# A change to a kernel

A Trainium2 kernel in raw Bass. Each change is traced through the code before it is run; then its result is given, and at the end why.

## The inputs

From the reference program:

~~~python
kernel_name = 'mk_conv_preact_d2_conv_nchw512_6dc32e'
_drawn_inputs = setup_inputs
def setup_inputs(seed: int = 0):
    np.random.seed(seed)
    _w = jnp.asarray
    def _rec_inputs():
        import jax
        import jax.numpy as jnp
        _gk = jax.random.key(seed)
        x = -9.26e-05 + 0.9999 * jax.random.normal(jax.random.fold_in(_gk, 1), (32, 512, 48, 48), jnp.float32)
        return x
    x = _rec_inputs()
    def _L0_conv_setup():
        import jax, jax.numpy as jnp
        import numpy as np
        K = 3
        M = 4
        key = jax.random.key(seed)
        ks = jax.random.split(key, 10)
        N, C, H, W = (32, 512, 48, 48)
        Cm = C // M
        P = 512
        sc = 0.05
        x = jax.random.normal(ks[0], (N, C, H, W), jnp.float32)
        Wc = jax.random.normal(ks[1], (Cm, C), jnp.float32) * sc
        bc = jax.random.normal(ks[2], (Cm,), jnp.float32) * sc
        Wkk = jax.random.normal(ks[3], (K * K,), jnp.float32) * sc
        bkk = jax.random.normal(ks[4], (K * K,), jnp.float32) * sc
        Wck = jax.random.normal(ks[5], (Cm, 2), jnp.float32) * sc
        bck = jax.random.normal(ks[6], (Cm,), jnp.float32) * sc
        b_ad = jax.random.normal(ks[7], (Cm,), jnp.float32) * sc
        Wf = jax.random.normal(ks[8], (P, Cm), jnp.float32) * sc
        bf = jax.random.normal(ks[9], (P,), jnp.float32) * sc
        return {'x': x, 'Wc': Wc, 'bc': bc, 'Wkk': Wkk, 'bkk': bkk, 'Wck': Wck, 'bck': bck, 'b_ad': b_ad, 'Wf': Wf, 'bf': bf}
    _L0_conv_all = _L0_conv_setup()
    _L0_conv_in = {k: v for k, v in _L0_conv_all.items() if k in ('Wc', 'bc', 'Wkk', 'bkk', 'Wck', 'bck', 'b_ad', 'Wf', 'bf', )}
    del _L0_conv_all
    def _L1_conv_setup():
        import jax, jax.numpy as jnp
        import numpy as np
        key = jax.random.key(seed)
        k1, k2 = jax.random.split(key)
        B, Cin, Cout, K, H, W = (32, 16, 16, 3, 256, 256)
        x = jax.random.normal(k1, (1, B * Cin, H, W), dtype=jnp.float32)
        kernels = jax.random.normal(k2, (B * Cout, Cin, K, K), dtype=jnp.float32)
        return {'x': x, 'kernels': kernels, 'batch_size': B}
    _L1_conv_all = _L1_conv_setup()
    _L1_conv_in = {k: v for k, v in _L1_conv_all.items() if k in ('kernels', )}
    del _L1_conv_all
    return {
        "x": x,
        "L0_conv_Wc": _L0_conv_in["Wc"],
        "L0_conv_bc": _L0_conv_in["bc"],
        "L0_conv_Wkk": _L0_conv_in["Wkk"],
        "L0_conv_bkk": _L0_conv_in["bkk"],
        "L0_conv_Wck": _L0_conv_in["Wck"],
        "L0_conv_bck": _L0_conv_in["bck"],
        "L0_conv_b_ad": _L0_conv_in["b_ad"],
        "L0_conv_Wf": _L0_conv_in["Wf"],
        "L0_conv_bf": _L0_conv_in["bf"],
        "L1_conv_kernels": _L1_conv_in["kernels"],
    }
def setup_inputs(seed=0):
    import zlib
    import numpy as np
    out = dict(_drawn_inputs(seed))
    spreads = {}
    factors = {'L0_conv_bc': 8.0,
     'L0_conv_Wkk': 64.0,
     'L0_conv_bkk': 27.782,
     'L0_conv_b_ad': 44.279,
     'L0_conv_bf': 24.515}
    for name, (base, spread) in spreads.items():
        noise = np.random.default_rng([zlib.crc32(name.encode()), seed]).standard_normal(out[name].shape)
        drawn = base * np.exp(spread * noise) if base else spread * noise
        out[name] = jnp.asarray(drawn.astype(out[name].dtype))
    for name, factor in factors.items():
        out[name] = (out[name] * factor).astype(out[name].dtype)
    return out
~~~

## The kernel

This version passes the check below. Parts that the changes do not touch are left out, as marked.

~~~python
from contextlib import ExitStack
import concourse.bass as bass
from concourse import mybir
F32 = mybir.dt.float32
F32R = mybir.dt.float32r
F16 = mybir.dt.float16
ALU = mybir.AluOpType
ACT = mybir.ActivationFunctionType
AX = mybir.AxisListType
P = 128
N, C, H, W = 32, 512, 48, 48
Q = C // P
PX = H * W
CM = 128
TAPS = 9
GC = 16
GQ = P // GC
G = C // GC
OR_ = 6
IR = OR_ + 2
NB = H // OR_
M6 = OR_ * GC
BW = NB * W
SLOTS = H + 2
TILES = [(0, 10), (10, 10), (20, 10), (30, 10), (40, 8)]
NT = len(TILES)
MAXW = 480
UNITS = NT * Q
# ... lines 29 to 37 stand in the diff
    while r < r0 + rows:
        e = min(r0 + rows, (r // OR_ + 1) * OR_)
        out.append((r, e - r))
        r = e
    return out
PARTS = [row_parts(r0, rows) for r0, rows in TILES]
PART_SUM = [sum(len(p) for p in PARTS[:t]) for t in range(NT + 1)]
X1_OPS = Q * PART_SUM[NT]
def x1_count(t, c):
# ... lines 47 to 53 stand in the diff
    sc_w = scratch.rearrange("n (q p) s w -> n p q (s w)", q=Q)
    sc_r = scratch.rearrange("n (q j c) s w -> n q c j (s w)", q=Q, c=GC)
    with ExitStack() as ctx:
        def sb(name, shape, dt=F32):
            return ctx.enter_context(nc.sbuf_tensor(name, shape, dt))
        def bank(name):
            return ctx.enter_context(nc.psum_tensor(name, [P, 512], F32))
        def sem(name):
            return ctx.enter_context(nc.semaphore(name))
        xb = sb("xb", [P, Q, PX])
        x1b = sb("x1b", [P, Q, OR_, NB, W])
        mrow = sb("mrow", [P, Q, W])
        tb = sb("tb", [P, 3, GQ, NB, W])
        fh = sb("fh", [P, H + 2, W + 2], F32R)
        fl = sb("fl", [P, H + 2, W + 2], F32R)
# ... lines 69 to 75 stand in the diff
        dynl = sb("dynl", [P, TAPS, CM], F32R)
        dtmp = sb("dtmp", [P, TAPS, CM])
        wc = sb("wc", [P, Q, CM])
        wch = sb("wch", [P, Q, CM], F32R)
        wcl = sb("wcl", [P, Q, CM], F32R)
        wfh = sb("wfh", [P, C], F32R)
        wfl = sb("wfl", [P, C], F32R)
        rows = sb("rows", [P, 3, CM])
        ind = sb("ind", [P, GQ, GC])
# ... lines 85 to 88 left out
        bcc = sb("bcc", [P, 1])
        badc = sb("badc", [P, 1])
        bfc = sb("bfc", [P, Q])
        kk9 = sb("kk9", [P, 2, TAPS])
        eps = sb("eps", [P, 2])
        kout = sb("kout", [P, 4])
        bst = sb("bst", [P, Q, NT, 6])
        mv = sb("mv", [P, Q, 2])
        cent = sb("cent", [P, Q, TAPS + 1])
        mx = sb("mx", [P, Q, TAPS])
        negm = sb("negm", [P, Q])
        va = sb("va", [P, 6, Q])
        ggs = sb("ggs", [P, TAPS + 1])
        gk = sb("gk", [P, TAPS])
        sums = sb("sums", [P, Q, PART_SUM[NT]])
# ... lines 104 to 106 left out
        spread = sb("spread", [P, 2, Q, GQ])
        vt = sb("vt", [P, 5, G])
        s_t = sb("s_t", [P, G])
        b_t = sb("b_t", [P, G])
        pac = [bank(f"pac{i}") for i in range(C_BANKS)]
        pb = [bank(f"pb{i}") for i in range(2)]
        pd = [bank(f"pd{i}") for i in range(2)]
        ps = bank("ps")
        const_in = sem("const_in")
# ... lines 116 to 121 stand in the diff
        kmax_all = sem("kmax_all")
        kmax_part = sem("kmax_part")
        vec_const = sem("vec_const")
        dve_const = sem("dve_const")
        dve_prep = sem("dve_prep")
        dve_dyn = sem("dve_dyn")
# ... lines 128 to 133 stand in the diff
        sd_done = sem("sd_done")
        sd2_done = sem("sd2_done")
        negm_done = sem("negm_done")
# ... lines 137 to 146 left out
        b_mm = sem("b_mm")
        y_hi = sem("y_hi")
        y_lo = sem("y_lo")
        c_mm = sem("c_mm")
        x1_done = sem("x1_done")
# ... lines 152 to 157 left out
        def f32(ap):
            return ap.bitcast(F32)
        wcs = dtmp[:, 0:Q, :]
        stage = tb[:, :, :, :, :].rearrange("p a j b w -> p (a j b w)").rearrange("p (g m) -> p g m", m=M6)
# ... lines 162 to 167 stand in the diff
            if not isinstance(value, int) or value > 0:
                eng.wait_ge(semaphore, value)
        def images(eng, step):
            step(0, d=False)
            step(1)
            with eng.Fori(2, N - 1) as n:
                step(n)
            step(N - 1, more=False)
        block = ctx.enter_context(nc.Block())
# ... lines 177 to 185 stand in the diff
                dst = sc_w[n]
                src = x1b[:, :, :, :, :].rearrange("p q k b w -> p q (k b w)")
                sp.dma_start(dst[:, :, 0:BW], src[:, :, 0:BW]).then_inc(x1_out, 16)
                sp.dma_start(dst[:, :, BW:BW + W], mrow[:, :, :]).then_inc(x1_out, 16)
                sp.dma_start(dst[:, :, BW + W:5 * BW + W], src[:, :, BW:5 * BW]).then_inc(x1_out, 16)
                sp.dma_start(dst[:, :, 5 * BW + W:5 * BW + 2 * W], mrow[:, :, :]).then_inc(x1_out, 16)
                sp.dma_start(dst[:, :, 5 * BW + 2 * W:], src[:, :, 5 * BW:]).then_inc(x1_out, 16)
# ... lines 193 to 202 stand in the diff
                    sp.dma_start(t_slot(c)[k:k + GC].rearrange("c j b w -> c j (b w)"),
                                 sc_r[n, c, :, :, at:at + BW]).then_inc(t_in[c], 16)
# ... lines 205 to 224 stand in the diff
                             (rows[:, 2, :], bck.partition_broadcast(P)), (kk9[:, 0, :], wkk.partition_broadcast(P)),
                             (kk9[:, 1, :], bkk.partition_broadcast(P)), (bcc[:, :], bc.rearrange("(p a) -> p a", a=1)),
                             (badc[:, :], b_ad.rearrange("(p a) -> p a", a=1)), (bfc[:, :], bf),
                             (dtmp[0:1, Q, :], bc.rearrange("(a p) -> a p", a=1)),
                             (dtmp[32:33, Q, :], bc.rearrange("(a p) -> a p", a=1))):
                sp.dma_start(dst, src).then_inc(const_in, 16)
            sp.wait_ge(vec_const, 1)
            for p in range(IR):
                lo, hi = max(0, p - 2), min(OR_ - 1, p)
                k, at = partition_of(p), 2 - p + lo
                sp.dma_start(stage[k:k + GC, :, lo * GC:(hi + 1) * GC],
# ... lines 236 to 244 stand in the diff
        def _(pool):
            pool.memset(ind[:, :, :], 1.0 / GC).then_inc(pool_const, 1)
            pool.memset(ind8[:, :], 1.0).then_inc(pool_const, 1)
            pool.wait_ge(pool_const, 2)
            for n, (base, mult, step_) in enumerate(((0, 1, -GC), (GC - 1, -1, GC))):
                pool.affine_select(out=ind[:, :, :], in_=ind[:, :, :], compare_op=ALU.is_ge, fill=0.0, base=base,
                                   pattern=[[step_, GQ], [0, GC]], channel_multiplier=mult).then_inc(pool_const, 1)
                pool.affine_select(out=ind8[:, :], in_=ind8[:, :], compare_op=ALU.is_ge, fill=0.0, base=base,
                                   pattern=[[step_, GQ]], channel_multiplier=mult).then_inc(pool_const, 1)
# ... lines 254 to 256 left out
            def d_groups(n, groups):
                for g in groups:
                    pool.wait_ge(hl_hi, n * G + g + 1)
                    pool.tensor_tensor(hl[:, g % HL_RING, 1, :, 1:W + 1], un[:, g % U_RING], hl[:, g % HL_RING, 0, :, 1:W + 1],
                                       ALU.subtract).then_inc(hl_lo, 1)
# ... lines 262 to 267 left out
        def _(act):
            def d_groups(n, groups):
                for g in groups:
                    if g % GQ == 0:
                        act.wait_ge(t_in[g // GQ], (n + 1) * 16 * IR)
                    if g == 0:
                        act.wait_ge(st_done, n + 1)
                    reached(act, hl_lo, n * G + g - U_RING + 1)
                    act.activation(un[:, g % U_RING], t_slot(g // GQ)[:, g % GQ], ACT.Identity,
                                   bias=b_t[:, g:g + 1], scale=s_t[:, g:g + 1]).then_inc(u_done, 1)
                    act.wait_ge(u_done, n * G + g + 1)
                    reached(act, d_mm, n * G + g - HL_RING + 1)
                    act.activation(hl[:, g % HL_RING, 0, :, 1:W + 1], un[:, g % U_RING], ACT.Copy).then_inc(hl_hi, 1)
            def f_high(n, t):
                r0, nr = TILES[t]
                act.wait_ge(a_mm, n * UNITS + Q * (t + 1))
                if t == 0:
                    reached(act, b_mm, n * NT)
                act.activation(fh[:, r0 + 1:r0 + 1 + nr, 1:W + 1], pac[t % 2][:, 0:nr * W].rearrange("p (r w) -> p r w", w=W),
                               ACT.Relu).then_inc(f_hi, 1)
            def a_phase(n, d):
                for t, (r0, nr) in enumerate(TILES):
                    for c in range(Q):
                        i = t * Q + c
# ... lines 292 to 303 stand in the diff
                f_high(n, NT - 1)
            def y_high(n, t):
# ... lines 306 to 312 stand in the diff
                    act.wait_ge(nmean_done, n + 1)
                reached(act, sq_done, n * Q + c)
                act.activation(xs[:, :, :, :].rearrange("p a b m -> p (a b m)")[:, 0:PX], x1b[:, c].rearrange("p k b w -> p (k b w)"),
                               ACT.Square, bias=nmean[:, c:c + 1], accum_out=m2[:, c:c + 1]).then_inc(sq_done, 1)
            def root_first(n):
                act.wait_ge(stat_mm, 3 * n + 2)
                act.activation(va[:, 3, :], ps[:, 8:8 + Q], ACT.Sqrt, bias=eps[:, 0:1]).then_inc(sd_done, 1)
            def root_second(n):
                act.wait_ge(stat_mm2, 2 * n + 2)
                act.activation(vt[:, 0, :], ps[:, 96:96 + G], ACT.Sqrt, bias=eps[:, 1:2],
                               scale=XSCALE ** -2).then_inc(sd2_done, 1)
# ... lines 324 to 345 stand in the diff
            root_second(N - 1)
            d_groups(N - 1, range(G))
        @block.vector
        def _(vec):
            def chain(semaphore, n, per_image):
                count = [0]
                def go(ins):
                    count[0] += 1
                    assert count[0] <= per_image
                    ins.then_inc(semaphore, 1)
                    vec.wait_ge(semaphore, n * per_image + count[0])
                return go
            def constants():
                go = chain(dve_const, 0, 8)
# ... lines 360 to 378 left out
                vec.tensor_reduce(kout[:, 0:1], stage_flat, AX.X, ALU.max, apply_absolute_value=True).then_inc(kmax_part, 1)
                vec.wait_ge(kmax_all, 1)
                go(vec.tensor_scalar(kout[:, 3:4], kout[:, 1:2], 1e-30, 1.0 / WSCALE, ALU.max, ALU.mult))
                go(vec.reciprocal(kout[:, 0:1], kout[:, 3:4]))
                go(vec.tensor_scalar(kout[:, 2:3], kout[:, 3:4], 1.0 / XSCALE, None, ALU.mult))
                go(vec.tensor_scalar(kh_flat, stage_flat, kout[:, 0:1], None, ALU.mult))
                vec.scalar_tensor_tensor(out=kl_flat, in0=stage_flat, scalar=kout[:, 0:1], in1=kh_flat,
                                         op0=ALU.mult, op1=ALU.subtract).then_inc(vec_const, 2)
            def inverse_root(out_, sd, half_v, go):
                go(vec.reciprocal(out_, sd))
# ... lines 389 to 427 stand in the diff
                for c in range(Q):
                    ins = vec.tensor_scalar(wcs[:, c, :], wc[:, c, :], va[:, 5, c:c + 1], None, ALU.mult)
# ... lines 430 to 451 stand in the diff
            def x1_means(n):
                vec.wait_ge(x1_done, (n + 1) * X1_OPS)
                vec.tensor_reduce(vb[:, 0, :], sums[:, :, :], AX.X, ALU.add).then_inc(dve_stat, 1)
                vec.wait_ge(dve_stat, STAT_LINKS * n + 1)
                vec.tensor_scalar(nmean[:, :], vb[:, 0, :], -1.0 / PX, None, ALU.mult).then_inc(nmean_done, 1)
            def x1_group_means(n):
                vec.wait_ge(stat_mm2, 2 * n + 1)
                reached(vec, x1_out, n * 80)
                vec.tensor_scalar(mrow[:, :, :], ps[:, 32:32 + Q].unsqueeze(2).to_broadcast([P, Q, W]), -1.0, None,
                                  ALU.mult).then_inc(mrow_done, 1)
                vec.tensor_tensor(vb[:, 1, :], ps[:, 32:32 + Q], nmean[:, :], ALU.subtract).then_inc(dve_stat, 1)
                vec.wait_ge(dve_stat, STAT_LINKS * n + 2)
                vec.tensor_tensor(vb[:, 2, :], vb[:, 1, :], vb[:, 1, :], ALU.mult).then_inc(dve_stat, 1)
            def x1_variances(n):
                vec.wait_ge(sq_done, (n + 1) * Q)
                vec.wait_ge(dve_stat, STAT_LINKS * n + 3)
                vec.scalar_tensor_tensor(out=vb[:, 0, :], in0=m2[:, :], scalar=1.0 / PX, in1=vb[:, 2, :],
                                         op0=ALU.mult, op1=ALU.add).then_inc(dve_stat, 1)
                vec.wait_ge(dve_stat, STAT_LINKS * n + 4)
                mask = ind8[:, :].unsqueeze(1).to_broadcast([P, Q, GQ])
                vec.tensor_tensor(spread[:, 0], nmean[:, :].unsqueeze(2).to_broadcast([P, Q, GQ]), mask, ALU.mult)
                vec.tensor_tensor(spread[:, 1], vb[:, 0, :].unsqueeze(2).to_broadcast([P, Q, GQ]), mask,
                                  ALU.mult).then_inc(stat_ready2, 1)
            def x1_scales(n):
                vec.wait_ge(sd2_done, n + 1)
                vec.tensor_scalar(vt[:, 1, :], ps[:, 96:96 + G], -0.5 * XSCALE ** -2, -0.5 * EPS * XSCALE ** -2, ALU.mult,
                                  ALU.add).then_inc(dve_stat, 1)
                vec.wait_ge(dve_stat, STAT_LINKS * n + 5)
                at = [5]
                def go(ins):
                    at[0] += 1
                    ins.then_inc(dve_stat, 1)
                    vec.wait_ge(dve_stat, STAT_LINKS * n + at[0])
                reached(vec, u_done, n * G)
                go(inverse_root(s_t[:, :], vt[:, 0, :], vt[:, 1, :], go))
                vec.tensor_tensor(b_t[:, :], ps[:, 64:64 + G], s_t[:, :], ALU.mult).then_inc(st_done, 1)
                assert at[0] == STAT_LINKS
            def x_low(n, i):
                t, c = divmod(i, Q)
                r0, nr = TILES[t]
                vec.wait_ge(xs_hi, n * UNITS + i + 1)
                vec.scalar_tensor_tensor(out=xs[:, i % XS_RING, 1, 0:nr * W], in0=xb[:, c, r0 * W:(r0 + nr) * W],
                                         scalar=negm[:, c:c + 1], in1=f32(xs[:, i % XS_RING, 0, 0:nr * W]),
                                         op0=ALU.add, op1=ALU.subtract).then_inc(xs_lo, 1)
            def f_low(n, t):
                r0, nr = TILES[t]
                vec.wait_ge(f_hi, n * NT + t + 1)
                vec.scalar_tensor_tensor(out=fl[:, r0 + 1:r0 + 1 + nr, 1:W + 1],
                                         in0=pac[t % 2][:, 0:nr * W].rearrange("p (r w) -> p r w", w=W), scalar=0.0,
                                         in1=f32(fh[:, r0 + 1:r0 + 1 + nr, 1:W + 1]), op0=ALU.max,
                                         op1=ALU.subtract).then_inc(f_lo, 1)
# ... lines 503 to 525 stand in the diff
                vec.scalar_tensor_tensor(out=dst, in0=pd[g % 2][0:M6, 0:BW].rearrange("p (b w) -> p b w", w=W),
                                         scalar=kout[0:M6, 2:3], in1=dst, op0=ALU.mult, op1=ALU.add).then_inc(out_done, 1)
            def step(n, d=True, more=True):
                for t in range(NT):
                    for c in range(Q):
# ... lines 531 to 573 stand in the diff
        @block.tensor
        def _(pe):
            def three(acc, high_w, low_w, high_x, low_x, start, stop):
                pe.matmul(acc, high_w, high_x, start=start, stop=False)
                pe.matmul(acc, high_w, low_x, start=False, stop=False)
                return pe.matmul(acc, low_w, high_x, start=False, stop=stop)
            def a_tile(n, t):
                nr = TILES[t][1]
                if t >= 2:
                    pe.wait_ge(f_lo, n * NT + t - 1)
                acc = pac[t % 2][:, 0:nr * W]
                pe.matmul(acc.rearrange("p (r w) -> p r w", w=W), bmat[:, :], onesr[:, :].unsqueeze(1).to_broadcast([P, nr, W]),
                          start=True, stop=False)
                for c in range(Q):
                    i = t * Q + c
# ... lines 589 to 594 stand in the diff
                reached(pe, y_lo, n * NT + t - 1 if t >= 2 else n * NT)
                acc = pb[t % 2][:, 0:nr * W].rearrange("p (r w) -> p r w", w=W)
                for k in range(TAPS):
# ... lines 598 to 614 stand in the diff
                acc = pd[g % 2][0:M6, 0:BW].rearrange("p (b w) -> p b w", w=W)
                s = g % HL_RING
                for dx in range(3):
# ... lines 618 to 630 stand in the diff
            def x1_group_means(n):
                pe.wait_ge(nmean_done, n + 1)
                pe.matmul(ps[:, 32:32 + Q], ind_m, nmean[:, :], start=True, stop=True).then_inc(stat_mm2, 1)
            def x1_spread(n):
                pe.wait_ge(stat_ready2, n + 1)
                pe.matmul(ps[:, 64:64 + 2 * G], ones[:, :], spread[:, :, :, :].rearrange("p a q j -> p (a q j)"),
                          start=True, stop=True).then_inc(stat_mm2, 1)
            def step(n, d=True, more=True):
                pe.wait_ge(wc_done, n + 1)
# ... lines 640 to 671 stand in the diff
def kernel(x, L0_conv_Wc, L0_conv_bc, L0_conv_Wkk, L0_conv_bkk, L0_conv_Wck, L0_conv_bck, L0_conv_b_ad, L0_conv_Wf,
           L0_conv_bf, L1_conv_kernels):
# ... lines 674 to 700 left out
~~~

## The check

Each version is built for the chip and then run in the instruction-level simulator with its race detector on. The run must end, and the outputs must be finite and agree with the reference within bounds. A version can fail by a data race, a semaphore race, a deadlock, NaN or inf, wrong values, a read of memory that it has not written, or a refusal by the build. The simulator fills memory that was never written with NaN and refuses most reads of bytes that still belong to an earlier tile.

## Change 1, to the kernel above

~~~diff
--- before.py
+++ after.py
@@ -29,9 +29,16 @@
 EPS = 1e-5
 XSCALE = 256.0
 WSCALE = 8192.0
-XS_RING, HL_RING, U_RING = 3, 4, 2
+XS_RING, HL_RING, U_RING = 5, 4, 2
 C_BANKS = 3
+C_AFTER = (2, 4, 6, 8)
+D_FIRST = 7
 EARLY = 3
+AT_SUMS = (10, 12)
+AT_MEANS = 9
+AT_ROOT, AT_SCALED = 14, 13
+AT_SQUARES = (11, 16, 21, 26)
+AT_VARIANCES = 30
 PX_BLOCK = 16
 def row_parts(r0, rows):
     out, r = [], r0
@@ -47,7 +54,7 @@
     return Q * PART_SUM[t] + (c + 1) * len(PARTS[t])
 def partition_of(p):
     return GC * {0: 6, 7: 7}.get(p, p - 1)
-T_SLOT = [0, 1, 2, 0]
+T_SLOT = [0, 1, 0, 1]
 def build(nc, x, wct, bc, wkk, bkk, wck, bck, b_ad, wft, bf, kt, out):
     x_d = x.rearrange("n (q p) h w -> n p q (h w)", q=Q)
     scratch = nc.dram_tensor("x1_rows", (N, C, SLOTS, W), F32, kind="Internal").ap()
@@ -69,7 +76,6 @@
         k_h = sb("k_h", [P, G, 3, M6], F16)
         k_l = sb("k_l", [P, G, 3, M6], F16)
         xs = sb("xs", [P, XS_RING, 2, MAXW], F32R)
-        yp = sb("yp", [P, 2, 2, MAXW], F32R)
         hl = sb("hl", [P, HL_RING, 2, NB, W + 2], F16)
         un = sb("un", [P, U_RING, NB, W])
         dynh = sb("dynh", [P, TAPS, CM], F32R)
@@ -116,6 +122,7 @@
         kt_in = sem("kt_in")
         x_in = [sem(f"x_in{c}") for c in range(Q)]
         t_in = [sem(f"t_in{c}") for c in range(Q)]
+        staged = sem("staged")
         x1_out = sem("x1_out")
         stored = [sem(f"stored{c}") for c in range(Q)]
         pool_const = sem("pool_const")
@@ -128,6 +135,9 @@
         dve_stat = sem("dve_stat")
         prep_done = sem("prep_done")
         stat_ready = sem("stat_ready")
+        cent_done = sem("cent_done")
+        dyn_sum = sem("dyn_sum")
+        dyn_hi = sem("dyn_hi")
         stat_mm = sem("stat_mm")
         stat_mm2 = sem("stat_mm2")
         stat_ready2 = sem("stat_ready2")
@@ -162,6 +172,7 @@
         stage_flat = tb[:, :, :, :, :].rearrange("p a j b w -> p (a j b w)")
         kh_flat = k_h[:, :, :, :].rearrange("p g t m -> p (g t m)")
         kl_flat = k_l[:, :, :, :].rearrange("p g t m -> p (g t m)")
+        x_stage = stage_flat[:, 2 * GQ * BW:2 * GQ * BW + PX]
         def t_slot(c):
             return tb[:, T_SLOT[c], :, :, :]
         def reached(eng, semaphore, value):
@@ -177,9 +188,13 @@
         @block.sync
         def _(sp):
             def load_x(n):
-                reached(sp, x1_done, n * X1_OPS)
                 for c in range(Q):
+                    reached(sp, x1_done, (n - 1) * X1_OPS + x1_count(NT - 1, c) if not isinstance(n, int) or n else 0)
                     sp.dma_start(xb[:, c, :], x_d[n, :, c, :]).then_inc(x_in[c], 16)
+            def stage_x(n):
+                for c in range(Q):
+                    sp.wait_ge(prep_done, 2 * Q * n + 2 * c)
+                    sp.dma_start(x_stage, x_d[n, :, c, :]).then_inc(staged, 16)
             def write_x1(n):
                 sp.wait_ge(x1_done, (n + 1) * X1_OPS)
                 sp.wait_ge(mrow_done, n + 1)
@@ -193,10 +208,7 @@
             def load_t(n, c):
                 if c == 0:
                     sp.wait_ge(x1_out, (n + 1) * 80)
-                if c == 3:
-                    sp.wait_ge(stored[0], (n + 1) * 16)
-                else:
-                    reached(sp, stored[3 if c == 0 else c], n * 16)
+                reached(sp, stored[(c + 2) % Q], (n + 1 if c >= 2 else n) * 16)
                 for p in range(IR):
                     at = {0: 5 * BW + W, 1: 0, 6: 5 * BW + 2 * W, 7: W}.get(p, (p - 1) * BW + W)
                     k = partition_of(p)
@@ -205,20 +217,25 @@
             def store(n, c):
                 sp.wait_ge(out_done, n * G + (c + 1) * GQ)
                 sp.dma_start(out[n, c], t_slot(c)[0:M6].rearrange("p j b w -> p (j b w)")).then_inc(stored[c], 16)
-            def d_first(n):
-                for c in range(3):
-                    load_t(n, c)
+            def d_rest(n):
                 store(n, 0)
-                load_t(n, 3)
+                load_t(n, 2)
             def step(n, d=True, more=True):
                 if d:
-                    d_first(n - 1)
+                    load_t(n - 1, 1)
                 if more:
+                    stage_x(n + 1)
                     load_x(n + 1)
+                if d:
+                    d_rest(n - 1)
                 write_x1(n)
                 if d:
-                    for c in range(1, Q):
-                        store(n - 1, c)
+                    store(n - 1, 1)
+                    load_t(n - 1, 3)
+                    store(n - 1, 2)
+                load_t(n, 0)
+                if d:
+                    store(n - 1, 3)
             load_x(0)
             for dst, src in ((wc[:, :, :], wct), (dtmp[:, 0:4, :].rearrange("p a b -> p (a b)"), wft),
                              (rows[:, 0, :], wck[0].partition_broadcast(P)), (rows[:, 1, :], wck[1].partition_broadcast(P)),
@@ -236,9 +253,12 @@
                              kt[:, :, at * GC:(at + hi - lo + 1) * GC]).then_inc(kt_in, 16)
             sp.wait_ge(vec_const, 3)
             images(sp, step)
-            d_first(N - 1)
-            for c in range(1, Q):
-                store(N - 1, c)
+            load_t(N - 1, 1)
+            d_rest(N - 1)
+            store(N - 1, 1)
+            load_t(N - 1, 3)
+            store(N - 1, 2)
+            store(N - 1, 3)
             for c in range(Q):
                 sp.wait_ge(stored[c], N * 16)
         @block.gpsimd
@@ -292,12 +312,14 @@
                         if i == 0:
                             act.wait_ge(negm_done, n + 1)
                             reached(act, sq_done, n * Q)
+                        if t == 0:
+                            act.wait_ge(x_in[c], (n + 1) * 16)
                         reached(act, a_mm, n * UNITS + i - XS_RING + 1)
                         act.activation(xs[:, i % XS_RING, 0, 0:nr * W], xb[:, c, r0 * W:(r0 + nr) * W], ACT.Identity,
                                        bias=negm[:, c:c + 1]).then_inc(xs_hi, 1)
                     if t:
                         f_high(n, t - 1)
-                    if d and t == 2:
+                    if d and t == 1:
                         root_second(n - 1)
                 if d:
                     d_groups(n - 1, range(EARLY))
@@ -306,7 +328,7 @@
                 nr = TILES[t][1]
                 act.wait_ge(b_mm, n * NT + t + 1)
                 reached(act, c_mm, n * UNITS + Q * (t - 1) if t >= 2 else n * UNITS)
-                act.activation(yp[:, t % 2, 0, 0:nr * W], pb[t % 2][:, 0:nr * W], ACT.Identity,
+                act.activation(xs[:, t % 2, 0, 0:nr * W], pb[t % 2][:, 0:nr * W], ACT.Identity,
                                bias=badc[:, 0:1]).then_inc(y_hi, 1)
             def square(n, c):
                 if c == 0:
@@ -324,22 +346,25 @@
             def step(n, d=True, more=True):
                 a_phase(n, d)
                 if d:
-                    d_groups(n - 1, range(EARLY, GQ))
+                    d_groups(n - 1, range(EARLY, D_FIRST))
+                act.wait_ge(dyn_sum, n + 1)
+                act.activation(dynh[:, :, :], dtmp[:, :, :], ACT.Relu).then_inc(dyn_hi, 1)
                 for t in range(NT - 1):
                     y_high(n, t)
                 if d:
-                    d_groups(n - 1, range(GQ, GQ + EARLY))
+                    d_groups(n - 1, range(D_FIRST, D_FIRST + EARLY))
                 y_high(n, NT - 1)
-                at = GQ + EARLY
-                for c in range(Q):
-                    if d:
-                        d_groups(n - 1, range(at, at + 3))
-                        at += 3
-                    square(n, c)
-                if d:
-                    d_groups(n - 1, range(at, G))
-                if more:
+                if d:
+                    for g in range(D_FIRST + EARLY, G):
+                        d_groups(n - 1, [g])
+                        if g == AT_ROOT and more:
+                            root_first(n + 1)
+                        if g in AT_SQUARES:
+                            square(n, AT_SQUARES.index(g))
+                else:
                     root_first(n + 1)
+                    for c in range(Q):
+                        square(n, c)
             act.wait_ge(vec_const, 3)
             root_first(0)
             images(act, step)
@@ -389,39 +414,51 @@
                 go(vec.tensor_tensor(sd, out_, out_, ALU.mult))
                 go(vec.tensor_tensor(sd, sd, half_v, ALU.mult))
                 return vec.scalar_tensor_tensor(out=out_, in0=sd, scalar=1.5, in1=out_, op0=ALU.add, op1=ALU.mult)
-            def prep_pieces(n):
+            def prep_pieces(n, first=False):
                 def stats(c, t):
                     r0, nr = TILES[t]
-                    if t == 0:
-                        vec.wait_ge(x_in[c], (n + 1) * 16)
-                    ins = vec.bn_stats(bst[:, c, t, :], xb[:, c, r0 * W:(r0 + nr) * W])
+                    if t == 0 and first:
+                        vec.wait_ge(x_in[c], 16)
+                    elif t == 0:
+                        vec.wait_ge(staged, ((n - 1) * Q + c + 1) * 16)
+                    src = xb[:, c, :] if first else x_stage
+                    ins = vec.bn_stats(bst[:, c, t, :], src[:, r0 * W:(r0 + nr) * W])
                     if t == NT - 1:
                         ins.then_inc(prep_done, 1)
-                def maxima(c):
-                    src = xb[:, c, :].rearrange("p (k r l w) -> p k l r w", k=3, r=PX_BLOCK, l=3)
-                    for k in range(3):
-                        ins = vec.tensor_reduce(mx[:, c, 3 * k:3 * k + 3], src[:, k], AX.XY, ALU.max)
-                    ins.then_inc(prep_done, 1)
+                def maxima(c, k):
+                    src = (xb[:, c, :] if first else x_stage).rearrange("p (k r l w) -> p k l r w", k=3, r=PX_BLOCK, l=3)
+                    ins = vec.tensor_reduce(mx[:, c, 3 * k:3 * k + 3], src[:, k], AX.XY, ALU.max)
+                    if k == 2:
+                        ins.then_inc(prep_done, 1)
                 pieces = []
                 for c in range(Q):
-                    pieces += [(stats, (c, t)) for t in range(NT)] + [(maxima, (c,))]
+                    pieces += [(stats, (c, t)) for t in range(NT)] + [(maxima, (c, k)) for k in range(3)]
                 return pieces
-            def prep_end(n):
-                go = chain(dve_prep, n, 8)
+            PREP_LINKS = 8
+            def prep_means(n):
                 vec.wait_ge(prep_done, 2 * Q * (n + 1))
                 vec.tensor_copy(cent[:, :, 0:TAPS], mx[:, :, :])
                 for c in range(Q):
                     ins = vec.bn_aggr(mv[:, c, :], bst[:, c].rearrange("p t s -> p (t s)"))
                 ins.then_inc(stat_ready, 1)
+            def prep_variances(n):
                 vec.wait_ge(stat_mm, 3 * n + 1)
                 vec.tensor_scalar(negm[:, :], ps[:, 0:Q], -1.0, None, ALU.mult).then_inc(negm_done, 1)
                 vec.wait_ge(negm_done, n + 1)
-                go(vec.tensor_tensor(va[:, 0, :], mv[:, :, 0], negm[:, :], ALU.add))
-                go(vec.tensor_tensor(va[:, 1, :], va[:, 0, :], va[:, 0, :], ALU.mult))
+                vec.tensor_tensor(va[:, 0, :], mv[:, :, 0], negm[:, :], ALU.add).then_inc(dve_prep, 1)
+                vec.wait_ge(dve_prep, PREP_LINKS * n + 1)
+                vec.tensor_tensor(va[:, 1, :], va[:, 0, :], va[:, 0, :], ALU.mult).then_inc(dve_prep, 1)
+                vec.wait_ge(dve_prep, PREP_LINKS * n + 2)
                 vec.tensor_tensor(va[:, 2, :], va[:, 1, :], mv[:, :, 1], ALU.add).then_inc(stat_ready, 1)
                 for c in range(Q):
                     vec.tensor_scalar(cent[:, c, 0:TAPS], cent[:, c, 0:TAPS], negm[:, c:c + 1], None, ALU.add)
-                vec.tensor_copy(cent[:, :, TAPS], va[:, 0, :])
+                vec.tensor_copy(cent[:, :, TAPS], va[:, 0, :]).then_inc(cent_done, 1)
+            def prep_scaled(n):
+                at = [2]
+                def go(ins):
+                    at[0] += 1
+                    ins.then_inc(dve_prep, 1)
+                    vec.wait_ge(dve_prep, PREP_LINKS * n + at[0])
                 vec.wait_ge(sd_done, n + 1)
                 go(vec.tensor_scalar(va[:, 4, :], ps[:, 8:8 + Q], EPS, -0.5, ALU.add, ALU.mult))
                 go(inverse_root(va[:, 5, :], va[:, 3, :], va[:, 4, :], go))
@@ -430,22 +467,28 @@
                 ins.then_inc(stat_ready, 1)
                 vec.wait_ge(stat_ready, 3 * (n + 1))
                 go(vec.tensor_copy(wch[:, :, :], wcs[:, :, :]))
+                assert at[0] == PREP_LINKS
                 vec.tensor_tensor(wcl[:, :, :], wcs[:, :, :], f32(wch[:, :, :]), ALU.subtract).then_inc(wc_done, 1)
-            def dynamic_kernel(n):
-                go = chain(dve_dyn, n, 5)
+            DYN_LINKS = 3
+            def dyn_inputs(n):
                 vec.wait_ge(stat_mm, 3 * n + 3)
-                go(vec.tensor_scalar(ggs[:, :], ps[:, 16:16 + TAPS + 1], bcc[:, 0:1], 0.0, ALU.add, ALU.max))
-                go(vec.scalar_tensor_tensor(out=gk[:, :], in0=kk9[:, 0, :], scalar=ggs[:, TAPS:TAPS + 1], in1=kk9[:, 1, :],
-                                            op0=ALU.mult, op1=ALU.add))
+                vec.tensor_scalar(ggs[:, :], ps[:, 16:16 + TAPS + 1], bcc[:, 0:1], 0.0, ALU.add, ALU.max).then_inc(dve_dyn, 1)
+                vec.wait_ge(dve_dyn, DYN_LINKS * n + 1)
+                vec.scalar_tensor_tensor(out=gk[:, :], in0=kk9[:, 0, :], scalar=ggs[:, TAPS:TAPS + 1], in1=kk9[:, 1, :],
+                                         op0=ALU.mult, op1=ALU.add).then_inc(dve_dyn, 1)
+            def dyn_maxima(n):
                 for k in range(TAPS):
                     ins = vec.scalar_tensor_tensor(out=dtmp[:, k, :], in0=rows[:, 1, :], scalar=ggs[:, k:k + 1], in1=rows[:, 2, :],
                                                    op0=ALU.mult, op1=ALU.add)
-                go(ins)
+                ins.then_inc(dve_dyn, 1)
+            def dyn_global(n):
+                vec.wait_ge(dve_dyn, DYN_LINKS * n + 3)
                 for k in range(TAPS):
                     ins = vec.scalar_tensor_tensor(out=dtmp[:, k, :], in0=rows[:, 0, :], scalar=gk[:, k:k + 1], in1=dtmp[:, k, :],
                                                    op0=ALU.mult, op1=ALU.add)
-                go(ins)
-                go(vec.tensor_scalar(dynh[:, :, :], dtmp[:, :, :], 0.0, None, ALU.max))
+                ins.then_inc(dyn_sum, 1)
+            def dyn_low(n):
+                vec.wait_ge(dyn_hi, n + 1)
                 vec.scalar_tensor_tensor(out=dynl[:, :, :], in0=dtmp[:, :, :], scalar=0.0, in1=f32(dynh[:, :, :]),
                                          op0=ALU.max, op1=ALU.subtract).then_inc(dyn_done, 1)
             STAT_LINKS = 9
@@ -503,23 +546,22 @@
             def y_low(n, t):
                 nr = TILES[t][1]
                 vec.wait_ge(y_hi, n * NT + t + 1)
-                vec.scalar_tensor_tensor(out=yp[:, t % 2, 1, 0:nr * W], in0=pb[t % 2][:, 0:nr * W], scalar=badc[:, 0:1],
-                                         in1=f32(yp[:, t % 2, 0, 0:nr * W]), op0=ALU.add,
+                vec.scalar_tensor_tensor(out=xs[:, t % 2, 1, 0:nr * W], in0=pb[t % 2][:, 0:nr * W], scalar=badc[:, 0:1],
+                                         in1=f32(xs[:, t % 2, 0, 0:nr * W]), op0=ALU.add,
                                          op1=ALU.subtract).then_inc(y_lo, 1)
-            def residual(n, t):
-                if t == 0:
+            def residual(n, t, c):
+                if t == 0 and c == 0:
                     reached(vec, x1_out, n * 80)
-                for c in range(Q):
-                    vec.wait_ge(c_mm, n * UNITS + t * Q + c + 1)
-                    acc = pac[(t * Q + c) % C_BANKS]
-                    r0 = TILES[t][0]
-                    for j, (r, m) in enumerate(PARTS[t]):
-                        k, b = r % OR_, r // OR_
-                        vec.scalar_tensor_tensor(
-                            out=x1b[:, c, k:k + m, b, :], in0=acc[:, (r - r0) * W:(r - r0 + m) * W].rearrange("p (r w) -> p r w", w=W),
-                            scalar=bfc[:, c:c + 1], in1=xb[:, c, r * W:(r + m) * W].rearrange("p (r w) -> p r w", w=W),
-                            op0=ALU.add, op1=ALU.add,
-                            accum_out=sums[:, c, PART_SUM[t] + j:PART_SUM[t] + j + 1]).then_inc(x1_done, 1)
+                vec.wait_ge(c_mm, n * UNITS + t * Q + c + 1)
+                acc = pac[(t * Q + c) % C_BANKS]
+                r0 = TILES[t][0]
+                for j, (r, m) in enumerate(PARTS[t]):
+                    k, b = r % OR_, r // OR_
+                    vec.scalar_tensor_tensor(
+                        out=x1b[:, c, k:k + m, b, :], in0=acc[:, (r - r0) * W:(r - r0 + m) * W].rearrange("p (r w) -> p r w", w=W),
+                        scalar=bfc[:, c:c + 1], in1=xb[:, c, r * W:(r + m) * W].rearrange("p (r w) -> p r w", w=W),
+                        op0=ALU.add, op1=ALU.add,
+                        accum_out=sums[:, c, PART_SUM[t] + j:PART_SUM[t] + j + 1]).then_inc(x1_done, 1)
             def output(n, g):
                 vec.wait_ge(d_mm, n * G + g + 1)
                 dst = t_slot(g // GQ)[0:M6, g % GQ]
@@ -531,43 +573,57 @@
                         x_low(n, t * Q + c)
                     if t:
                         f_low(n, t - 1)
-                    if d and t == 0:
-                        x1_variances(n - 1)
-                    if d and t == 2:
+                    if d and t == 1:
                         x1_scales(n - 1)
                 f_low(n, NT - 1)
-                dynamic_kernel(n)
-                if d:
-                    for g in range(GQ):
+                dyn_steps = [dyn_inputs, dyn_maxima, dyn_global]
+                for g in range(D_FIRST):
+                    if d:
                         output(n - 1, g)
+                    if dyn_steps:
+                        dyn_steps.pop(0)(n)
+                    if g == D_FIRST - 2:
+                        dyn_low(n)
+                pieces = prep_pieces(n + 1) if more else []
+                share = -(-len(pieces) // (Q * (NT - 1) + 1))
+                def some_pieces(pieces):
+                    for what, args in pieces[:share]:
+                        what(*args)
+                    return pieces[share:]
                 y_low(n, 0)
                 for t in range(1, NT):
+                    for c in range(Q):
+                        residual(n, t - 1, c)
+                        pieces = some_pieces(pieces)
                     y_low(n, t)
-                    residual(n, t - 1)
-                residual(n, NT - 1)
-                x1_means(n)
-                pieces = prep_pieces(n + 1) if more else []
-                if not d:
-                    x1_group_means(n)
-                for g in range(GQ, G) if d else ():
-                    output(n - 1, g)
-                    if g == GQ + EARLY:
+                late = {D_FIRST: (0, 1), D_FIRST + 1: (2, 3)}
+                for g in range(D_FIRST, G):
+                    for c in late.get(g, ()):
+                        residual(n, NT - 1, c)
+                        pieces = some_pieces(pieces)
+                    if d:
+                        output(n - 1, g)
+                    if g == D_FIRST + 1:
+                        x1_means(n)
+                    if g == AT_MEANS:
                         x1_group_means(n)
-                    if g >= GQ + 4:
-                        for what, args in pieces[:(2 if g % 4 == 0 else 1)]:
-                            what(*args)
-                        pieces = pieces[(2 if g % 4 == 0 else 1):]
-                for what, args in pieces:
-                    what(*args)
-                if more:
-                    prep_end(n + 1)
+                        if more:
+                            prep_means(n + 1)
+                    if g == AT_SUMS[0] and more:
+                        prep_variances(n + 1)
+                    if g == AT_SCALED and more:
+                        prep_scaled(n + 1)
+                    if g == AT_VARIANCES:
+                        x1_variances(n)
+                assert not pieces
             constants()
             vec.wait_ge(pool_const, 6)
-            for what, args in prep_pieces(0):
+            for what, args in prep_pieces(0, first=True):
                 what(*args)
-            prep_end(0)
+            prep_means(0)
+            prep_variances(0)
+            prep_scaled(0)
             images(vec, step)
-            x1_variances(N - 1)
             x1_scales(N - 1)
             for g in range(G):
                 output(N - 1, g)
@@ -589,6 +645,16 @@
                     pe.wait_ge(xs_lo, n * UNITS + i + 1)
                     three(acc, wch[:, c, :], wcl[:, c, :], xs[:, i % XS_RING, 0, 0:nr * W], xs[:, i % XS_RING, 1, 0:nr * W],
                           False, c == Q - 1).then_inc(a_mm, 1)
+            def c_unit(n, t, c):
+                nr = TILES[t][1]
+                if c == 0:
+                    pe.wait_ge(y_lo, n * NT + t + 1)
+                i = t * Q + c
+                if i >= C_BANKS:
+                    j = i - C_BANKS
+                    pe.wait_ge(x1_done, n * X1_OPS + x1_count(j // Q, j % Q))
+                three(pac[i % C_BANKS][:, 0:nr * W], wfh[:, c * P:(c + 1) * P], wfl[:, c * P:(c + 1) * P],
+                      xs[:, t % 2, 0, 0:nr * W], xs[:, t % 2, 1, 0:nr * W], True, True).then_inc(c_mm, 1)
             def b_tile(n, t):
                 r0, nr = TILES[t]
                 pe.wait_ge(f_lo, n * NT + min(t + 2, NT))
@@ -598,17 +664,10 @@
                     dy, dx = divmod(k, 3)
                     ins = three(acc, dynh[:, k, :], dynl[:, k, :], fh[:, r0 + dy:r0 + dy + nr, dx:dx + W],
                                 fl[:, r0 + dy:r0 + dy + nr, dx:dx + W], k == 0, k == TAPS - 1)
-                ins.then_inc(b_mm, 1)
-            def c_tile(n, t):
-                nr = TILES[t][1]
-                pe.wait_ge(y_lo, n * NT + t + 1)
-                for c in range(Q):
-                    i = t * Q + c
-                    if i >= C_BANKS:
-                        j = i - C_BANKS
-                        pe.wait_ge(x1_done, n * X1_OPS + x1_count(j // Q, j % Q))
-                    three(pac[i % C_BANKS][:, 0:nr * W], wfh[:, c * P:(c + 1) * P], wfl[:, c * P:(c + 1) * P],
-                          yp[:, t % 2, 0, 0:nr * W], yp[:, t % 2, 1, 0:nr * W], True, True).then_inc(c_mm, 1)
+                    if k == TAPS - 1:
+                        ins.then_inc(b_mm, 1)
+                    if t and k in C_AFTER:
+                        c_unit(n, t - 1, C_AFTER.index(k))
             def d_group(n, g):
                 pe.wait_ge(hl_lo, n * G + g + 1)
                 reached(pe, out_done, n * G + g - 1)
@@ -618,13 +677,15 @@
                     ins = three(acc, k_h[:, g, dx, :], k_l[:, g, dx, :], hl[:, s, 0, :, dx:dx + W], hl[:, s, 1, :, dx:dx + W],
                                 dx == 0, dx == 2)
                 ins.then_inc(d_mm, 1)
-            def group_sums(n):
+            def group_mean(n):
                 pe.wait_ge(stat_ready, 3 * n + 1)
                 pe.matmul(ps[:, 0:Q], ind_m, mv[:, :, 0], start=True, stop=True).then_inc(stat_mm, 1)
+            def group_variance(n):
                 pe.wait_ge(stat_ready, 3 * n + 2)
                 pe.matmul(ps[:, 8:8 + Q], ind_m, va[:, 2, :], start=True, stop=True).then_inc(stat_mm, 1)
             def kernel_inputs(n):
                 pe.wait_ge(stat_ready, 3 * n + 3)
+                pe.wait_ge(cent_done, n + 1)
                 for c in range(Q):
                     ins = pe.matmul(ps[:, 16:16 + TAPS + 1], wcs[:, c, :], cent[:, c, :], start=c == 0, stop=c == Q - 1)
                 ins.then_inc(stat_mm, 1)
@@ -640,32 +701,33 @@
                 reached(pe, x1_done, n * X1_OPS)
                 for t in range(NT):
                     a_tile(n, t)
-                    if d and t == 1:
-                        x1_spread(n - 1)
                 kernel_inputs(n)
                 if d:
-                    for g in range(GQ):
+                    for g in range(D_FIRST):
                         d_group(n - 1, g)
                 pe.wait_ge(dyn_done, n + 1)
-                b_tile(n, 0)
-                for t in range(1, NT):
+                for t in range(NT):
                     b_tile(n, t)
-                    c_tile(n, t - 1)
-                c_tile(n, NT - 1)
-                if not d:
-                    x1_group_means(n)
-                for g in range(GQ, G) if d else ():
-                    d_group(n - 1, g)
-                    if g == GQ + 2:
+                late = {D_FIRST: (0, 1), D_FIRST + 1: (2, 3)}
+                for g in range(D_FIRST, G):
+                    for c in late.get(g, ()):
+                        c_unit(n, NT - 1, c)
+                    if d:
+                        d_group(n - 1, g)
+                    if g == AT_MEANS:
                         x1_group_means(n)
-                if more:
-                    group_sums(n + 1)
+                    if g == AT_SUMS[0] and more:
+                        group_mean(n + 1)
+                    if g == AT_SUMS[1] and more:
+                        group_variance(n + 1)
+                    if g == G - 1:
+                        x1_spread(n)
             ind_m = ind[:, :, :].rearrange("p j c -> p (j c)")
             pe.wait_ge(pool_const, 6)
             pe.wait_ge(vec_const, 3)
-            group_sums(0)
+            group_mean(0)
+            group_variance(0)
             images(pe, step)
-            x1_spread(N - 1)
             for g in range(G):
                 d_group(N - 1, g)
 INPUTS = ["x", "wct", "bc", "wkk", "bkk", "wck", "bck", "b_ad", "wft", "bf", "kt"]
~~~

### Trace

1. Hunks in order.
   - Constants: `XS_RING` goes 3 to 5, and schedule indices are added.
   - `T_SLOT` becomes `[0, 1, 0, 1]`.
   - `yp` is removed. Its data goes to `xs[:, t % 2, ...]`.
   - New semaphores: `staged`, `cent_done`, `dyn_sum`, `dyn_hi`.
   - `x_stage` is a view of slot 2 of `tb`.
   - SP: `stage_x`, a per-chunk wait in `load_x`, and a new load/store order.
   - ACT: waits on `x_in`, writes `dynh`, and interleaves squares and `root_first` with the D groups.
   - DVE: prep and the dynamic kernel are split into parts. `residual` is per chunk. Prep pieces sit between residuals.
   - PE: `c_unit` sits inside `b_tile`, and the `ps` matmuls move.

2. Space. Two more `xs` slots cost 2·2·480·4 = 7680 bytes. `yp` gave back 2·2·480·4 = 7680, so there is no growth. `x_stage` starts at 2·8·384 = 6144 and runs 2304 of the 3072 elements in slot 2, so it is in bounds. `T_SLOT` no longer uses slot 2.

3. Does `x_stage` collide with the weight staging in `tb`? `stage_x(1)` follows `sp.wait_ge(vec_const, 3)`, and `kl_flat`, the last printed reader of `stage_flat`, carries `.then_inc(vec_const, 2)`. No collision.

4. `x_stage` is one buffer for four chunks. The DMA of image 1, chunk c, waits for `prep_done` ≥ 8+2c. Image 0 leaves 8, and each chunk adds one in `stats` and one in `maxima` at k=2. So chunk 1 needs 10, after all readers of chunk 0. DVE waits for `staged` ≥ ((n-1)·4+c+1)·16: 16, 32, 48, 64 for image 1, and 80 for image 2 chunk 0. Only one staging DMA is in flight at a time, so the Trainium skill's DMA-page warning about two DMAs sharing one semaphore does not bite.

5. Piece count: 4·(5+3) = 32, share = ceil(32/17) = 2. The sixteen residual calls of tiles 0..3 consume all 32, and the four late calls find none. `assert not pieces` holds. With `more=False` the share is 0.

6. Who orders the `xb` load now that DVE stats no longer wait for it? ACT waits `x_in[c]` at t=0 before its read. `x_low` waits `xs_hi`, and `residual` waits `c_mm`, later in the same chain. For overwriting, `load_x(n+1)` chunk c waits `n*X1_OPS + x1_count(4, c)`, the last residual of that chunk. Every ACT and DVE read of that chunk precedes it through `a_mm`, `b_mm` and `c_mm`.

7. Tile slots. `load_t(n,0)` waits `stored[2]` ≥ 16n, `load_t(n,1)` waits `stored[3]` ≥ 16n, `load_t(n,2)` waits `stored[0]` ≥ 16(n+1), and `load_t(n,3)` waits `stored[1]` ≥ 16(n+1). Each names the previous owner of the slot. The stores wait for eight outputs apiece. The chunk 0 load follows `x1_out` ≥ 80(n+1), and later loads follow it on SP.

8. Can SP block the others in step n? `stage_x` needs DVE pieces, whose data SP itself supplies. `load_x` needs late residuals at g=7 and 8. Before g=8, ACT needs only t_in[0] and t_in[1], both issued earlier. ACT g=16 needs `load_t(n-1,2)`, after outputs 0..7. ACT g=24 needs `load_t(n-1,3)`, after `write_x1(n)`, whose `mrow_done` comes at DVE g=9. No cycle.

9. `xs` as y storage. `y_high(t)` waits `b_mm`, after all PE reads of phase A. At t=2 it waits `c_mm` ≥ Q·1, which frees slot 0. `square` overwrites elements 0..2303, slots 0, 1 and part of 2. It waits `nmean_done`, which follows all `x1_done`, hence all c units. The next image's `xs` writes wait `sq_done`. Closed.

10. PE inside `b_tile(1)`: the c units come after k=2,4,6,8. The first waits `y_lo` 1, given by `y_low(0)` after `y_high(0)` on `b_mm` 1. At k=8 `b_mm` is incremented before the unit, so ACT can proceed. Unit i=3 waits the residual of unit 0, which needs `c_mm` 1. Unit 19 waits unit 16, done by DVE at g=7, while PE is at g=8. The b group in `pb` stays open while c units start in `pac`. These are other banks, so by the PSUM page `start` clears nothing of it.
   Do c units overwrite `pac` banks still being read from phase A? `y_low(0)` follows `f_low(4)` on DVE, so no.

11. Dynamic kernel. `dtmp` holds `wcs`. `dyn_inputs` waits `stat_mm` 3n+3, so `kernel_inputs` has read `wcs` before `dyn_maxima` overwrites it. `gk` and `dtmp` are covered by `dve_dyn` 3n+3. ACT waits `dyn_sum`, writes `dynh`, and DVE waits `dyn_hi` at g=5. ACT first finishes D groups 3..6. Group 6 needs `d_mm` 3 and `hl_lo` 5, reachable with outputs 0..5 not held up. `prep_scaled` writes `wcs` at g=13, after the `dyn_hi` wait.

12. Prep counts. `dve_prep`: 2 in variances, then 3 for va4, 4..7 for the inverse root, 8 for `wch`. The assert holds. `stat_ready` is 3n+1, +2, +3 in the three parts. `kernel_inputs` also waits `cent_done`, covering the `cent` writes after the second increment. `dve_stat` still ends at 9.

13. `ps` is one bank, so any two engines on it must be ordered.
   - `x1_group_means` on PE follows `nmean_done`, and DVE reads after `stat_mm2`.
   - `group_mean(n+1)` waits `stat_ready` from `prep_means`, issued after those DVE reads.
   - `group_variance` waits the increment after `negm` was read.
   - `root_first` reads next, and DVE waits `sd_done`.
   - `x1_spread` waits `stat_ready2` from g=30, after both.
   - `root_second` and `x1_scales` run at t=1. PE next writes `ps` in `kernel_inputs`, after tile 4, which waits `xs_lo` and `f_lo` produced later on both engines.

   No pair is left open.

14. Waits at g=10..14: DVE g=10 needs `group_mean` at PE g=10. PE g=12 needs DVE g=10. ACT g=14 needs PE g=12. DVE g=13 needs ACT g=14, whose group 14 needs only `d_mm` 11 and `hl_lo` 13. It proceeds. Squares end at g=26, before `x1_variances` at 30, and spread at PE g=31 follows.

15. Ends. Step 0 has no D work. ACT runs `root_first(1)` then the squares, DVE still walks g, and the waits match. After the last step, `x1_variances` and `x1_spread` are already done, ACT runs `root_second(N-1)`, and SP loads 1, 2, 3 with the stores between. Relu plus `max - dynh` on ACT/DVE gives the same split as before.

16. Weighing. The pool engine's step and some rows are left out, but its printed group waits are order-only and unchanged. No fault was found. The riskiest new access is the single `x_stage` buffer, closed by `sp.wait_ge(prep_done, 2 * Q * n + 2 * c)`, with the `xs` reuse next. The forecast is a pass.

Verdict before the run: it passes the check (chance of passing: 84 in 100).

### Result

The version passed the check.

## Why change 1 passed

A near version failed with a data race:

~~~text
PsumBankConflict: PSUM bank conflict (core 0): PE WRITE(ps) and the earlier DVE READ(ps) both use PSUM bank 7, partitions 0-31, and nothing orders them: the earlier instruction is DVE instruction #214 and engine PE is only synchronized with DVE instructions through #212.
Prior Instruction I-2355 : DVE TensorTensor out=[dt.float32@vb_set+4:[[12, 128], [1, 4]]] in=[dt.float32@ps_set+32:[[512, 128], [1, 4]], dt.float32@nmean_set:[[4, 128], [1, 4]]] op=AluOpType.subtract  update:S[dve_stat]++1
[cut]
~~~

From that version to this one:

~~~diff
--- before.py
+++ after.py
@@ -35,5 +35,5 @@
 D_FIRST = 7
 EARLY = 3
-AT_SUMS = (9, 11)
+AT_SUMS = (10, 12)
 AT_MEANS = 9
 AT_ROOT, AT_SCALED = 14, 13
@@ -606,8 +606,8 @@
                     if g == D_FIRST + 1:
                         x1_means(n)
+                    if g == AT_MEANS:
+                        x1_group_means(n)
                         if more:
                             prep_means(n + 1)
-                    if g == AT_MEANS:
-                        x1_group_means(n)
                     if g == AT_SUMS[0] and more:
                         prep_variances(n + 1)
~~~

The version holds. Its most fragile place is the `ps` bank, which several statistics share.

In the near version DVE ran `prep_means(n + 1)` at `g == D_FIRST + 1`, which is 8, and `x1_group_means(n)` only at `AT_MEANS`, 9. `group_mean(n + 1)` on PE waits only `stat_ready`, 3n+1 for its image, and the last `bn_aggr` of `prep_means` supplies it. PE could therefore write `ps[:, 0:Q]` while DVE was still to read `ps[:, 32:32 + Q]`.

The message names that reader: DVE #214, the subtract into `vb` from `ps_set+32` and `nmean_set`, with PE synchronized only through #212. It calls the write only `PE WRITE(ps)`. The PE write in `x1_group_means` is ordered before that read by `stat_mm2`, and the later PE writes of `ps` wait for DVE work that follows the read, which leaves `group_mean`.

Here `prep_means` follows `x1_group_means` under `if g == AT_MEANS:`. Between them stands `vec.wait_ge(dve_stat, STAT_LINKS * n + 2)`, which the subtract's own increment satisfies. So `stat_ready` can rise only after the read has completed.

The rule is from the PSUM page and the message: guard PSUM by bank and quadrant. Columns 0 and 32 are disjoint but share bank 7.

On a chip. No chip run of this version is shown, and a pass in the simulator leaves that open.

The trace in hindsight. Step 13 decided the case: it treats `ps` as one bank and closes the pair by "waits `stat_ready` from `prep_means`, issued after those DVE reads". The `dve_stat` wait inside `x1_group_means`, which that step does not quote, also holds `prep_means` back until the read has completed.

Step 16 named `x_stage` as the riskiest access, while the near version broke at `ps`. The recounts agree: 32 pieces at 2 per call, `dve_prep` 8, `dve_stat` 9, and group 14 needing `d_mm` 11 and `hl_lo` 13.

Step 16 leaves the Pool step open because its lines are not printed. The pass settles that point, and bears out the finding of steps 8 and 14 that the waits form no cycle, for the simulator only.

To carry over. When statistics work sharing one PSUM bank is rescheduled, find which increment lets PE write the bank again, and check that every other engine's read of any column of that bank completes before it.
